# A change to a kernel

A Trainium2 kernel in raw Bass. Each change is traced through the code before it is run; then its result is given, and at the end why.

## The inputs

The reference program's inputs, by name, type and shape:

~~~text
x: float32 [16, 64, 512]
ctx_1024: float32 [16, 1601, 512]
L0_xattn_Wq1: float32 [512, 512]
L0_xattn_Wk1: float32 [512, 512]
L0_xattn_Wv1: float32 [512, 512]
L0_xattn_Wq2: float32 [512, 512]
L0_xattn_Wk2: float32 [512, 512]
L0_xattn_Wv2: float32 [512, 512]
L0_xattn_fc1_w: float32 [512, 512]
L0_xattn_fc1_b: float32 [512]
L0_xattn_fc2_w: float32 [512, 512]
L0_xattn_fc2_b: float32 [512]
L0_xattn_ln1_g: float32 [512]
L0_xattn_ln1_b: float32 [512]
L0_xattn_ln2_g: float32 [512]
L0_xattn_ln2_b: float32 [512]
L0_xattn_ln3_g: float32 [512]
L0_xattn_ln3_b: float32 [512]
L0_attn_W_in: float32 [1536, 512]
L0_attn_conv_w: float32 [768, 4]
L0_attn_conv_b: float32 [768]
L0_attn_W_gates: float32 [1536, 768]
L0_attn_b_gates: float32 [1536]
L0_attn_forget_base: float32 [768]
L0_attn_W_out: float32 [512, 768]
L0_ffn_gate_w: float32 [8, 512]
L0_ffn_gate_proj_w: float32 [8, 1024, 512]
L0_ffn_up_proj_w: float32 [8, 1024, 512]
L0_ffn_down_proj_w: float32 [8, 512, 1024]
~~~

## The kernel

This version passes the check below. Parts that the changes do not touch are left out, as marked.

~~~python
from contextlib import ExitStack
import concourse.bass as bass
from concourse import mybir
from concourse.alu_op_type import AluOpType as ALU
ACT = mybir.ActivationFunctionType
AX_X = mybir.AxisListType.X
F32 = mybir.dt.float32
U32 = mybir.dt.uint32
F32R = mybir.dt.float32r
I16 = mybir.dt.int16
P = 128
B, S, D = 16, 64, 512
T = B * S
NT = T // P
DC = D // P
SK = 1601
KT = SK // P
TAIL = SK - KT * P
KH = KT // 2
KA = KH * P + TAIL
HID = 768
HC = HID // P
NE, TOPK, FF = 8, 2, 1024
FC = FF // P
CAP = int(1.25 * T / NE)
SLOTS = TOPK * CAP
NS = -(-SLOTS // P)
RING, AHEAD = 4, 3
LAST = SLOTS - (NS - 1) * P
TRASH = NE * SLOTS
EPS = 1e-5
SCALE = float((D // 16) ** -0.5)
NEG = -1e38
FLOOR = -5e37
NATS = 3
PIECES = ((0, 512, 512), (512, KA - 512, KH * P - 512))
GROUPS = (((0, 1, 2, 3), 0), ((4, 5, KT), 512), ((6, 7, 8, 9), KA), ((10, 11), KA + 512))
ATANH_TERMS = 9
def dense_groups():
    g = [("m1", c) for c in range(DC)]
    g += [("t0", i) for i in range(NT)]
    g += [("gt", c, h) for h in range(2) for c in range(DC)]
    g += [("e", h) for h in range(2)]
    g += [("v", i) for i in range(NT)]
    g += [("len", h) for h in range(2)]
    g += [("m2", c) for c in range(DC)]
    g += [("pt", i) for i in range(NT)]
    g += [("z", i) for i in range(NT)]
    g += [("t1", i) for i in range(NT)]
    g += [("q", c, h) for h in range(2) for c in range(DC)]
    g += [("z2", i) for i in range(NT)]
    g += [("t2", i) for i in range(NT)]
    g += [("f1", c, h) for h in range(2) for c in range(DC)]
    g += [("f2", i) for i in range(NT)]
    g += [("t4", i) for i in range(NT)]
    g += [("xh", c, h) for c in range(HC) for h in range(2)]
    g += [("ga", c, h) for c in range(HC) for h in range(2)]
    g += [("fg", c, h) for c in range(HC) for h in range(2)]
    g += [("ig", c, h) for h in range(2) for c in range(HC)]
    g += [("wo", i) for i in range(NT)]
    g += [("t5", i) for i in range(NT)]
    g += [("lg",), ("rk",)]
    return g
def perceiver_program(nc, a, out):
    with ExitStack() as ctx:
        def sb(name, shape, dt=F32):
            return ctx.enter_context(nc.sbuf_tensor(name, shape, dt))
        def sem(name):
            return ctx.enter_context(nc.semaphore(name))
        ps = ctx.enter_context(nc.psum_tensor("ps", [P, 8, 512], F32))
# ... lines 71 to 73 left out
        def bank(*g):
            return ps[:, group_at[g][0], :]
        def wait_bank_free(pe, *g):
            k, use = group_at[g]
            if use:
                pe.wait_ge(evacuated[k], use)
        def wait_filled(eng, *g):
            eng.wait_ge(filled[group_at[g][0]], group_at[g][1] + 1)
        def wait_evacuated(eng, *g):
            eng.wait_ge(evacuated[group_at[g][0]], group_at[g][1] + 1)
        def signals_filled(ins, *g):
            ins.then_inc(filled[group_at[g][0]], 1)
        def signals_evacuated(ins, *g):
            ins.then_inc(evacuated[group_at[g][0]], 1)
        BIG = 39016
        base = -(-nc.sbuf_base // 32) * 32
        big = sb("big", [P, BIG])
        xr = sb("xr", [P, NT, D])
        hr = sb("hr", [P, NT, D])
        ident = sb("ident", [P, P])
# ... lines 94 to 131 left out
        s_work = sb("s_work", [P, 2, 12])
        def at(off, *shape):
            n = 1
            for x in shape:
                n *= x
            assert off + n <= BIG, (off, shape)
            v = big[:, off:off + n]
            if len(shape) == 2:
                v = v.rearrange("p (a b) -> p a b", b=shape[1])
            return v
        def rounded(name, off, *shape):
            n = 1
            for x in shape:
                n *= x
            assert off + n <= BIG, (off, shape)
            return nc.alloc_sbuf_tensor_at(name, [P, *shape], F32R, offset=base + 4 * off)
        HT = 34920
        hT = at(HT, DC, T)
        wq1T, wk1T, m1 = at(6656, DC, D), at(8704, DC, D), at(10752, DC, D)
        wq2T, wk2T, gT = at(12800, DC, D), at(14848, DC, D), at(27712, DC, T)
        wv1, sP, m2, vv = at(31808, DC, D), at(33856, NT, P), at(21504, DC, D), at(17408, NT, D)
        ne, pad, sT = at(6656, NT, P), at(7680, NT, P), at(8704, NT, P)
        own, cmask, kidx_self, sel = (at(16896 + k * P, P) for k in range(4))
        zeros = at(23552, D)
        CW = (KT + 1) * D
        nat = [at(o, KT + 1, D) for o in (0, CW, 17408)]
        qT = at(13312, DC, T)
        cTd = [at(24064 + j * 2 * SK, 2, SK) for j in range(2)]
        cTp = at(30468, 2, SK)
        es, kpad = at(33670, KA + 1), at(34504, KA + 1)
        pts, osb = at(35338, KH + 1, P), at(36234, D)
        wv2 = at(CW, DC, D)
        fc1, fc2, f1T = at(CW + 2048, DC, D), at(CW + 4096, DC, D), at(17408, DC, T)
        wout, wga, win, alp = at(0, HC, D), at(4096, HC, 2 * HID), at(27712, DC, 2 * HID), at(27712, HC, T)
        xhc, gel = at(13312, HC, T), at(19456, HC, T)
        bet = [at(o, T) for o in (25600, 26624, 33856, HT, HT + 1024, HT + 2048)]
        hflat = hr[:].rearrange("p i d -> p (i d)")
        raw = [hflat[:, j * T:(j + 1) * T] for j in range(2)]
        sgi = [hflat[:, 2 * T + j * 512:2 * T + (j + 1) * 512] for j in range(2)]
        UW = (2 * DC) * P + D
        wraw = [at(4096 + j * UW, UW) for j in range(RING)]
        wsplit = [[rounded(f"w{j}{part}", 13312 + (2 * j + part) * UW, UW) for part in range(2)] for j in range(RING)]
        sg = [at(25600 + j * SLOTS, SLOTS) for j in range(2)]
        hid = [at(26240 + j * SLOTS, SLOTS) for j in range(2)]
        hsplit = [rounded(f"hsplit{j}", 26880 + j * 2 * SLOTS, 2 * SLOTS) for j in range(2)]
        xsplit = [[rounded(f"x{j}{part}", 28800 + (2 * j + part) * DC * SLOTS, DC, SLOTS) for part in range(2)]
                  for j in range(2)]
        yg = [at(33920 + j * 2 * D, TOPK, D) for j in range(4)]
        ytail = at(38016, D)
        ye = [at(j * NS * D, NS, D) for j in range(2)]
        xe = [hflat[:, j * NS * D:(j + 1) * NS * D].rearrange("p (s d) -> p s d", d=D) for j in range(2)]
        xs = nc.dram_tensor("xs", (TRASH + TOPK * T, D), F32, kind="Internal").ap()
        ys = nc.dram_tensor("ys", (TRASH, D), F32, kind="Internal").ap()
        x_in = [sem(f"x_in{j}") for j in range(4)]
        consts_in, lnw_in, wq1_in, wq2_in, wv1_in = map(sem, ("consts_in", "lnw_in", "wq1_in", "wq2_in", "wv1_in"))
        wv2_in, fc_in, win_in, wga_in, wout_in = map(sem, ("wv2_in", "fc_in", "win_in", "wga_in", "wout_in"))
        zero_set, xs_zeroed, consts_set = sem("zero_set"), sem("xs_zeroed"), sem("consts_set")
        ln_stats, ln_mv, ln_veps, ln_rstd, ln_norm, ln_gain, ln_out = map(
            sem, ("ln_stats", "ln_mv", "ln_veps", "ln_rstd", "ln_norm", "ln_gain", "ln_out"))
        res_sum, res_half = sem("res_sum"), sem("res_half")
        sa_step, sa_cnt, sa_shift, sa_exp, sa_prob = map(sem, ("sa_step", "sa_cnt", "sa_shift", "sa_exp", "sa_prob"))
        nat_in = [sem(f"nat_in{k}") for k in range(NATS)]
        ct_in = [sem(f"ct_in{j}") for j in range(2)]
        ct_done = [sem(f"ct_done{s}") for s in range(2)]
        ct_evac = [sem(f"ct_evac{s}") for s in range(2)]
        pad_cleared, e_done, cnt_done, misc_done, misc_read = map(
            sem, ("pad_cleared", "e_done", "cnt_done", "misc_done", "misc_read"))
        len_step, shifted, bias_done, exp_done = map(sem, ("len_step", "shifted", "bias_done", "exp_done"))
        st_step, gap_done, factor_done, norm_done = map(sem, ("st_step", "gap_done", "factor_done", "norm_done"))
        pt_done = [sem(f"pt_done{s}") for s in range(2)]
        pt_evac = [sem(f"pt_evac{s}") for s in range(2)]
        pv_done, o_copied, o_done, o_evac = map(sem, ("pv_done", "o_copied", "o_done", "o_evac"))
        conv_step, conv_done, lac_step, lac_done = map(sem, ("conv_step", "conv_done", "lac_step", "lac_done"))
        alpha_done, square_done, alpha_reset, beta_done = map(sem, ("alpha_done", "square_done", "alpha_reset", "beta_done"))
# ... lines 206 to 217 left out
        LAC_STEPS = 2 + 3 + 2 + 2 * (ATANH_TERMS - 2) + 4
        block = ctx.enter_context(nc.Block())
        @block.sync
        def _(sp):
            def load(dst, src, signal):
                sp.dma_start(dst, src).then_inc(signal, 16)
            def weights(dst, src, signal):
                load(dst, src.rearrange("(c p) n -> p c n", p=P), signal)
# ... lines 226 to 229 left out
            for j in range(1, 4):
                load(xr[:, 2 * j:2 * j + 2, :], x_rows[:, 2 * j:2 * j + 2, :], x_in[j])
            for t, name in ((ident[:], "ident"), (own, "own"), (cmask, "cmask"), (kidx_self, "kidx_self"),
                            (sel, "sel"), (tri[:], "tri"), (ones[:], "ones"), (convw[:], "convw"), (fc1b[:], "fc1b"),
                            (convb[:], "convb"), (bgate[:], "bgate"), (fbase[:], "fbase"), (gwT[:], "gwT"),
                            (slot_at[:], "slot_at"), (eidx[:], "eidx"), (kidx[:], "kidx"),
                            (first_rows[:], "first_rows"), (swap[:], "swap"), (fold[:], "fold")):
                load(t, a[name], consts_in)
            weights(wv1, a["wv1"], wv1_in)
            weights(wq2T, a["wq2T"], wq2_in)
            weights(wk2T, a["wk2T"], wq2_in)
            load(lnw[:], a["lnw"].partition_broadcast(P), lnw_in)
            def load_context(n):
                k = n % NATS
                load(nat[k][:, 0:KT, :], a["ctx"][n, 0:KT * P, :].rearrange("(p k) d -> p k d", k=KT), nat_in[k])
                load(nat[k][0:TAIL, KT, :], a["ctx"][n, KT * P:SK, :], nat_in[k])
            def load_columns(n):
                load(cTd[n % 2], a["ctxT"][n], ct_in[n % 2])
            load_context(0)
            load_columns(0)
            for h in range(2):
                for c in range(DC):
                    wait_evacuated(sp, "q", c, h)
            sp.wait_ge(xs_zeroed, 16)
            load_context(1)
            load_columns(1)
            load_context(2)
            sp.wait_ge(e_done, 1)
            load_columns(2)
            for n in range(B - 3):
                sp.wait_ge(e_done, n + 2)
                load_columns(n + 3)
                sp.wait_ge(pv_done, n + 1)
                load_context(n + 3)
            sp.wait_ge(pv_done, B - 2)
            weights(wv2, a["wv2"], wv2_in)
            weights(fc1, a["fc1_w"], fc_in)
            weights(fc2, a["fc2_w"], fc_in)
            sp.wait_ge(pv_done, B)
            weights(win, a["w_inT"], win_in)
            weights(wout, a["w_outT"], wout_in)
            for i in range(NT):
                wait_filled(sp, "f2", i)
            weights(wga, a["w_gatesT"], wga_in)
            def load_unit(n, f, first=False):
                if not first:
                    sp.wait_ge(w_low, n * FC + (f - RING + 1))
                load(wraw[f % RING], a["w_units"][bass.ds(n * FC + f, 1), :, :].rearrange("o p w -> (o p) w"),
                     w_in[f % RING])
            def load_rows(n, j):
                rows = xs[bass.ds(n * SLOTS, SLOTS), :]
                load(xe[j][:, 0:NS - 1, :], rows[0:(NS - 1) * P, :].rearrange("(s p) d -> p s d", p=P), xe_in[j])
                load(xe[j][0:LAST, NS - 1, :], rows[(NS - 1) * P:SLOTS, :], xe_in[j])
            for c in range(HC):
                for h in range(2):
                    wait_filled(sp, "ig", c, h)
            for f in range(RING):
                load_unit(0, f, first=True)
            for i in range(NT):
                wait_filled(sp, "wo", i)
            sp.wait_ge(scattered, 16 * NT * TOPK)
            load_rows(0, 0)
            load_rows(1, 1)
            for f in range(RING, FC):
                load_unit(0, f)
            def expert_loads(n, j, last=False):
                for f in range(FC):
                    load_unit(n, f)
                    if f == 0 and not last:
                        sp.wait_ge(xt_done, n * NS)
                        load_rows(n + 1, 1 - j)
            with sp.Fori(0, NE // 2 - 1) as i:
# ... lines 302 to 305 left out
            for i in range(NT):
                sp.wait_ge(out_ready, i + 1)
                sp.dma_start(out_rows[:, i, :], xr[:, i, :]).then_inc(out_done, 16)
            sp.wait_ge(out_done, 16 * NT)
        @block.tensor
        def _(pe):
            def product(g, cols, pairs):
                wait_bank_free(pe, *g)
                for k, (lhsT, rhs) in enumerate(pairs):
                    mm = nc.tensor.matmul(bank(*g)[:, 0:cols], lhsT, rhs, start=(k == 0), stop=(k == len(pairs) - 1))
                signals_filled(mm, *g)
            def transpose_rows(g, rows):
                wait_bank_free(pe, *g)
                for c in range(DC):
                    mm = nc.tensor.transpose(bank(*g)[:, c * P:(c + 1) * P], rows[:, c * P:(c + 1) * P], ident[:])
                signals_filled(mm, *g)
            def tok(i):
                return slice(i * P, (i + 1) * P)
            def half(h):
                return slice(h * 512, (h + 1) * 512)
            pe.wait_ge(wq1_in, 32)
# ... lines 327 to 369 left out
                wait_evacuated(pe, "m2", c)
            for h in range(2):
                for i in range(4 * h, 4 * h + 4):
                    wait_evacuated(pe, "t1", i)
                for c in range(DC):
                    product(("q", c, h), 512, [(m2[:, d, tok(c)], hT[:, d, half(h)]) for d in range(DC)])
            for h in range(2):
                for c in range(DC):
                    wait_evacuated(pe, "q", c, h)
            def transpose_context(n):
                k = n % NATS
                pe.wait_ge(nat_in[k], 32 * (n // NATS + 1))
                for g, (tiles, _) in enumerate(GROUPS):
                    for side in range(2):
                        if 4 * n + g:
                            pe.wait_ge(ct_evac[side], 4 * n + g)
                        d = slice((2 + side) * P, (3 + side) * P)
                        for q, t in enumerate(tiles):
                            m = P if t < KT else TAIL
                            mm = nc.tensor.transpose(ps[:, side, q * P:q * P + m], nat[k][0:m, t, d], ident[0:m, 0:m])
                        mm.then_inc(ct_done[side], 1)
            def scores(n):
                pe.wait_ge(ct_in[n % 2], 16 * (n // 2 + 1))
                for side in range(2):
                    pe.wait_ge(ct_evac[side], 4 * n + 4)
                if n:
                    pe.wait_ge(shifted, n)
                else:
                    pe.wait_ge(pad_cleared, 1)
                for piece, (lo, *widths) in enumerate(PIECES):
                    for d in range(DC):
                        cT = cTd[n % 2] if d < 2 else cTp
                        for half in range(2):
                            col, w = half * KA + lo, widths[half]
                            mm = nc.tensor.matmul(ps[half * S:half * S + S, 2 + piece, 0:w], qT[:, d, n * S:(n + 1) * S],
                                                  cT[:, d % 2, col:col + w], start=(d == 0), stop=(d == DC - 1))
                mm.then_inc(e_done, 1)
            def transpose_probabilities(n):
                pe.wait_ge(exp_done, n + 1)
                for t in range(KH + 1):
                    m = P if t < KH else TAIL
                    mm = nc.tensor.transpose(ps[0:m, 4 + t // 4, (t % 4) * P:(t % 4 + 1) * P],
                                             es[:, t * P:t * P + m], ident[:])
                    if t == 3:
                        mm.then_inc(pt_done[0], 1)
                mm.then_inc(pt_done[1], 1)
            def values(n):
                k = n % NATS
                pe.wait_ge(pt_evac[0], n + 1)
                pe.wait_ge(pt_evac[1], 2 * n + 2)
                if n:
                    pe.wait_ge(o_copied, n)
                for t in range(KH):
                    for half in range(2):
                        mm = nc.tensor.matmul(ps[half * S:half * S + S, 6, :], pts[:, t, half * S:half * S + S],
                                              nat[k][:, half * KH + t, :], start=(t == 0), stop=(half == 1 and t == KH - 1))
                mm = nc.tensor.matmul(ps[0:S, 6, :], pts[0:TAIL, KH, 0:S], nat[k][0:TAIL, KT, :], start=False, stop=True)
                mm.then_inc(pv_done, 1)
            def transpose_output(n):
                pe.wait_ge(o_copied, n + 1)
                pe.wait_ge(misc_read, n + 2)
                for d in range(DC):
                    mm = nc.tensor.matmul(ps[:, 7, d * S:(d + 1) * S], osb[:, d * P:(d + 1) * P], fold[:],
                                          start=True, stop=True)
                mm.then_inc(o_done, 1)
            def exchange(n):
                if n >= 2:
                    pe.wait_ge(o_evac, n - 1)
                if n:
                    pe.wait_ge(misc_read, n)
                    mm = nc.tensor.matmul(ps[:, 7, 260:262], swap[:], s_stat[:, (n - 1) % 2, 0:2], start=True, stop=True)
                if n < B:
                    pe.wait_ge(cnt_done, n + 1)
                    mm = nc.tensor.matmul(ps[:, 7, 262:263], first_rows[:], s_cnt[:, n % 2:n % 2 + 1], start=True, stop=True)
                mm.then_inc(misc_done, 1)
            transpose_context(0)
            for n in range(B + 1):
                if n < B:
                    scores(n)
                if n:
                    transpose_probabilities(n - 1)
                if n >= 2:
                    transpose_output(n - 2)
                if n + 1 < B:
                    transpose_context(n + 1)
                exchange(n)
                if n:
                    values(n - 1)
            transpose_output(B - 1)
            pe.wait_ge(wv2_in, 16)
            pe.wait_ge(o_evac, B)
            for i in range(NT):
                product(("z2", i), 512, [(qT[:, d, tok(i)], wv2[:, d, :]) for d in range(DC)])
            for i in range(NT):
                pe.wait_ge(ln_out, NT + i + 1)
# ... lines 465 to 510 left out
            W = TOPK * NE
# ... lines 512 to 517 left out
            def slots(s):
                return P if s < NS - 1 else LAST
            def transpose_slots(n, j, s, first=False):
                if s == 0:
                    pe.wait_ge(xe_in[j], n["half"] * 32 + 32)
                if not (first and s == 0):
                    pe.wait_ge(xt_low, n["n"] * NS + s)
# ... lines 525 to 531 left out
                mm.then_inc(xt_done, 1)
            def gate_up(n, j, f, first=False):
                pe.wait_ge(w_low, n["n"] * FC + (f + 1))
                if f == 0:
# ... lines 536 to 538 left out
                for part in range(2):
# ... lines 540 to 545 left out
                    mm.then_inc(gu_done, 1)
            def down(n, f, first=False):
                pe.wait_ge(hid_low, n["n"] * (2 * FC) + (2 * f + 2))
                h, wh, wl = hsplit[f % 2], wsplit[f % RING][0][:, 2 * DC * P:UW], wsplit[f % RING][1][:, 2 * DC * P:UW]
# ... lines 550 to 558 left out
                mm.then_inc(down_done, 1)
            def expert(n, j, nxt, first=False, last=False):
                for f in range(FC):
                    if f < FC - 1:
                        gate_up(n, j, f + 1, first)
                    elif not last:
                        gate_up(nxt, 1 - j, 0)
                    down(n, f, first)
                    if f in (1, 3, 4) and not last:
                        transpose_slots(nxt, 1 - j, (f - 1 + 1) // 2)
            def nth(n, half):
                return {"n": n, "half": half}
            wait_evacuated(pe, "rk")
# ... lines 572 to 580 left out
        def _(act):
            def copy_out(dst, src_bank, g):
                wait_filled(act, *g)
                signals_evacuated(nc.scalar.copy(dst, src_bank), *g)
            def transposed_out(name, i):
                copy_out(hT[:, :, i * P:(i + 1) * P], bank(name, i).rearrange("p (c t) -> p c t", t=P), (name, i))
# ... lines 587 to 597 left out
            for h in range(2):
                act.wait_ge(sa_shift, h + 1)
                hs = slice(4 * h, 4 * h + 4)
                nc.scalar.activation(sP[:, hs, :], sP[:, hs, :], ACT.Exp, scale=SCALE).then_inc(sa_exp, 1)
            for c in range(2, DC):
                copy_out(m2[:, c, :], bank("m2", c), ("m2", c))
            for i in range(NT):
                copy_out(sT[:, i, :], bank("pt", i)[:, 0:P], ("pt", i))
            for i in range(NT):
                transposed_out("t1", i)
            for h in range(2):
                for c in range(DC):
                    copy_out(qT[:, c, h * 512:(h + 1) * 512], bank("q", c, h), ("q", c, h))
            def columns_out(n):
                for g, (tiles, col) in enumerate(GROUPS):
                    w = sum(P if t < KT else TAIL for t in tiles)
                    act.wait_ge(ct_done[0], 4 * n + g + 1)
                    nc.scalar.copy(cTp[:, 0, col:col + w], ps[:, 0, 0:w]).then_inc(ct_evac[0], 1)
            def probabilities_out(n):
                act.wait_ge(pt_done[1], n + 1)
                nc.scalar.copy(pts[:, 4:KH, :], ps[:, 5, 0:2 * P].rearrange("p (t q) -> p t q", q=P)).then_inc(pt_evac[1], 1)
                nc.scalar.copy(pts[0:TAIL, KH, :], ps[0:TAIL, 5, 2 * P:3 * P]).then_inc(pt_evac[1], 1)
            def output_out(n):
                act.wait_ge(o_done, n + 1)
                nc.scalar.copy(qT[:, :, n * S:(n + 1) * S],
                               ps[:, 7, 0:DC * S].rearrange("p (c q) -> p c q", q=S)).then_inc(o_evac, 1)
            def probabilities(n):
                j = n % 2
                act.wait_ge(bias_done, n + 1)
                nc.scalar.activation(es[:, 0:KA], es[:, 0:KA], ACT.Exp, bias=s_work[:, j, 0:1], scale=SCALE,
                                     accum_out=s_stat[:, j, 1:2]).then_inc(exp_done, 1)
            def factors(n):
                j = n % 2
                act.wait_ge(gap_done, n + 1)
                nc.scalar.activation(s_work[:, j, 4:6], s_work[:, j, 2:4], ACT.Exp, scale=SCALE).then_inc(factor_done, 1)
            def output_copy(n):
                j = n % 2
                act.wait_ge(norm_done, n + 1)
                act.wait_ge(pv_done, n + 1)
                nc.scalar.activation(osb, ps[:, 6, :], ACT.Copy, scale=s_work[:, j, 10:11]).then_inc(o_copied, 1)
            columns_out(0)
            for n in range(B + 1):
                if n:
                    probabilities_out(n - 1)
                if n >= 2:
                    output_out(n - 2)
                if n + 1 < B:
                    columns_out(n + 1)
                if n < B:
                    probabilities(n)
                if n:
                    factors(n - 1)
                    output_copy(n - 1)
            output_out(B - 1)
            for i in range(NT):
                transposed_out("t2", i)
            for h in range(2):
                for c in range(DC):
                    wait_filled(act, "f1", c, h)
                    signals_evacuated(nc.scalar.activation(f1T[:, c, h * 512:(h + 1) * 512], bank("f1", c, h),
                                                           ACT.Relu, bias=fc1b[:, c:c + 1]), "f1", c, h)
            act.wait_ge(lac_step, 2)
# ... lines 660 to 696 left out
            nc.scalar.activation(lg[:], lg[:], ACT.Exp).then_inc(rt_exp, 1)
            def split_high(n, f, first=False):
                act.wait_ge(w_in[f % RING], n * (16 * FC // RING) + (16 * (f // RING) + 16))
                if not first:
                    act.wait_ge(down_done, n * FC + (f - RING + 1))
                nc.scalar.copy(wsplit[f % RING][0][:], wraw[f % RING]).then_inc(w_high, 1)
            def slots_out(n, j, s):
                m = P if s < NS - 1 else LAST
                act.wait_ge(xt_done, n * NS + (s + 1))
                nc.scalar.copy(xsplit[j][0][:, :, s * P:s * P + m],
                               ps[:, 7, 0:DC * m].rearrange("p (c m) -> p c m", m=m)).then_inc(xt_high, 1)
            def tail_out(n, first=False):
                act.wait_ge(down_done, n * FC + FC)
                if not first:
                    act.wait_ge(y_evac, n * NS)
                nc.scalar.copy(ytail[0:LAST, :], ps[LAST:P, 4 + NS - 1, :]).then_inc(tail_high, 1)
            def expert(n, j, first=False, last=False, second=False):
                for f in range(FC):
                    act.wait_ge(gu_done, n * (2 * FC) + (2 * f + 1))
                    if not (first and f < 2):
                        act.wait_ge(hid_done, n * FC + (f - 1))
                    nc.scalar.activation(sg[f % 2], ps[:, f % 2, 0:SLOTS], ACT.Silu).then_inc(silu_done, 1)
                    act.wait_ge(hid_done, n * FC + (f + 1))
                    if not (first and f < 2):
                        act.wait_ge(down_done, n * FC + (f - 1))
                    nc.scalar.copy(hsplit[f % 2][:, 0:SLOTS], hid[f % 2]).then_inc(hid_high, 1)
                    if f == 0 and not first:
                        tail_out(n - 1, second)
# ... lines 725 to 743 left out
        def _(dve):
            V = nc.vector
            def norm_stats(L, i, src):
                n = L * NT + i + 1
                V.bn_stats(stats[:, i, :], src).then_inc(ln_stats, 1)
                dve.wait_ge(ln_stats, n)
                V.bn_aggr(mv[:, i, :], stats[:, i, :]).then_inc(ln_mv, 1)
            def norm_apply(L, i, src):
                dve.wait_ge(ln_rstd, L * NT + i + 1)
                V.tensor_scalar(hr[:, i, :], src, mv[:, i, 0:1], rstd[:, i:i + 1],
                                ALU.subtract, ALU.mult).then_inc(ln_norm, 1)
            def bc(col):
                return col.unsqueeze(2).to_broadcast([P, 4, P])
            def mask4(m):
                return m.unsqueeze(1).to_broadcast([P, 4, P])
# ... lines 759 to 767 left out
            def chained(ins):
                steps[0] += 1
                ins.then_inc(sa_step, 1)
                dve.wait_ge(sa_step, steps[0])
# ... lines 772 to 797 left out
            def residual(name, i, into):
                wait_filled(dve, name, i)
                ins = V.tensor_tensor(into, into, bank(name, i), ALU.add)
                signals_evacuated(ins, name, i)
                wait_evacuated(dve, name, i)
            for i in range(NT):
                residual("z", i, hr[:, i, :])
                norm_stats(1, i, hr[:, i, :])
                if i:
                    norm_apply(1, i - 1, hr[:, i - 1, :])
            norm_apply(1, NT - 1, hr[:, NT - 1, :])
            for h in range(2):
                for c in range(DC):
                    wait_evacuated(dve, "q", c, h)
            V.memset(ps[S:P, 3, PIECES[1][2]:PIECES[1][1]], 0.0).then_inc(pad_cleared, 1)
            e_cols = ps[:, 2:4, :].rearrange("p b k -> p (b k)")[:, 0:KA]
            def columns_out(n):
                for g, (tiles, col) in enumerate(GROUPS):
                    w = sum(P if t < KT else TAIL for t in tiles)
                    dve.wait_ge(ct_done[1], 4 * n + g + 1)
                    V.tensor_copy(cTp[:, 1, col:col + w], ps[:, 1, 0:w]).then_inc(ct_evac[1], 1)
            def count_keys(n):
                dve.wait_ge(e_done, n + 1)
                V.tensor_scalar(kpad[:, 0:KA], e_cols, 0.0, None, ALU.not_equal,
                                ALU.add, accum_out=s_cnt[:, n % 2:n % 2 + 1]).then_inc(cnt_done, 1)
            def probabilities_out(n):
                dve.wait_ge(pt_done[0], n + 1)
                V.tensor_copy(pts[:, 0:4, :], ps[:, 4, :].rearrange("p (t q) -> p t q", q=P)).then_inc(pt_evac[0], 1)
            def exchanged(n):
                dve.wait_ge(misc_done, n + 1)
                lo, hi = (0 if n else 2), (3 if n < B else 2)
                V.tensor_copy(s_stat[:, (n + 1) % 2, 2 + lo:2 + hi], ps[:, 7, 260 + lo:260 + hi]).then_inc(misc_read, 1)
                dve.wait_ge(misc_read, n + 1)
            def shift(n):
                j = n % 2
                length, c = s_stat[:, (n + 1) % 2, 4:5], s_work
                V.reciprocal(c[:, j, 11:12], length).then_inc(len_step, 1)
                V.tensor_scalar(kpad[:, 0:KA], kidx[:, 0:KA], length, NEG, ALU.is_ge, ALU.mult).then_inc(len_step, 1)
                dve.wait_ge(len_step, 3 * n + 2)
                V.tensor_tensor(c[:, j, 11:12], c[:, j, 11:12], length, ALU.mult).then_inc(len_step, 1)
                if n:
                    dve.wait_ge(pt_done[1], n)
                V.tensor_tensor_reduce(es[:, 0:KA], e_cols, kpad[:, 0:KA], 1.0, FLOOR, ALU.add, ALU.max,
                                       s_stat[:, j, 0:1]).then_inc(shifted, 1)
                dve.wait_ge(shifted, n + 1)
                V.tensor_scalar(c[:, j, 0:1], s_stat[:, j, 0:1], -SCALE, None, ALU.mult).then_inc(bias_done, 1)
# ... lines 844 to 851 left out
                V.tensor_tensor(c[:, j, 6:8], c[:, j, 4:6], sums, ALU.mult).then_inc(st_step, 1)
                dve.wait_ge(st_step, 4 * n + 2)
                V.tensor_tensor(c[:, j, 8:9], c[:, j, 6:7], c[:, j, 7:8], ALU.add).then_inc(st_step, 1)
                dve.wait_ge(st_step, 4 * n + 3)
                V.reciprocal(c[:, j, 9:10], c[:, j, 8:9]).then_inc(st_step, 1)
                dve.wait_ge(st_step, 4 * n + 4)
                dve.wait_ge(len_step, 3 * n + 3)
                V.scalar_tensor_tensor(c[:, j, 10:11], c[:, j, 9:10], c[:, j, 11:12], c[:, j, 4:5],
                                       ALU.mult, ALU.mult).then_inc(norm_done, 1)
            columns_out(0)
            for n in range(B + 1):
                if n:
                    probabilities_out(n - 1)
                if n < B:
                    count_keys(n)
                if n + 1 < B:
                    columns_out(n + 1)
                exchanged(n)
                if n < B:
                    shift(n)
                if n:
                    normaliser(n - 1)
            dve.wait_ge(lnw_in, 16)
            for i in range(NT):
                residual("z2", i, hr[:, i, :])
                norm_stats(2, i, hr[:, i, :])
# ... lines 878 to 881 left out
            def lac_chained(ins):
                lsteps[0] += 1
                ins.then_inc(lac_step, 1)
                dve.wait_ge(lac_step, lsteps[0])
# ... lines 886 to 921 left out
            for c in range(HC):
# ... lines 923 to 928 left out
                for k in range(3):
                    back = 3 - k
                    dve.wait_ge(conv_step, 3 * c + k + 1)
                    V.scalar_tensor_tensor(dst[:, :, back:S], src[:, :, 0:S - back], convw[:, c, k:k + 1],
                                           dst[:, :, back:S], ALU.mult, ALU.add)\
                        .then_inc(conv_step if k < 2 else conv_done, 1)
            for c in range(HC):
                dve.wait_ge(alpha_done, c + 1)
# ... lines 937 to 961 left out
            def rt_chained(ins):
                rsteps[0] += 1
                ins.then_inc(rt_step, 1)
                dve.wait_ge(rt_step, rsteps[0])
            def over_e(col, n=NT):
                return col.unsqueeze(2).to_broadcast([P, n, NE])
            wait_filled(dve, "lg")
# ... lines 969 to 1003 left out
            V.tensor_copy(gath[:], rt[:, 6, :]).then_inc(idx_done, 1)
            def split_low(n, f, first=False):
                dve.wait_ge(w_high, n * FC + (f + 1))
                V.tensor_tensor(wsplit[f % RING][1][:], wraw[f % RING], wsplit[f % RING][0][:].bitcast(F32),
                                ALU.subtract).then_inc(w_low, 1)
            def slots_low(n, j, s):
                m = P if s < NS - 1 else LAST
                dve.wait_ge(xt_high, n * NS + (s + 1))
                V.tensor_tensor(xsplit[j][1][:, :, s * P:s * P + m], ps[:, 7, 0:DC * m].rearrange("p (c m) -> p c m", m=m),
                                xsplit[j][0][:, :, s * P:s * P + m].bitcast(F32), ALU.subtract).then_inc(xt_low, 1)
            def results_out(n, j, half):
                dve.wait_ge(down_done, n * FC + FC)
                if half is not None:
                    dve.wait_ge(y_out[j], half * 32)
                for s in range(NS - 1):
                    V.tensor_copy(ye[j][:, s, :], ps[:, 4 + s, :]).then_inc(y_evac, 1)
                dve.wait_ge(tail_high, n + 1)
                V.tensor_tensor(ye[j][0:LAST, NS - 1, :], ps[0:LAST, 4 + NS - 1, :], ytail[0:LAST, :],
                                ALU.add).then_inc(y_evac, 1)
            def expert(n, j, half=None, first=False, last=False):
                for f in range(FC):
                    dve.wait_ge(gu_done, n * (2 * FC) + (2 * f + 2))
                    dve.wait_ge(silu_done, n * FC + (f + 1))
                    if not (first and f < 2):
                        dve.wait_ge(hid_low, n * (2 * FC) + (2 * f - 2))
                    V.tensor_tensor(hid[f % 2], sg[f % 2], ps[:, 2 + f % 2, 0:SLOTS], ALU.mult).then_inc(hid_done, 1)
                    dve.wait_ge(hid_high, n * FC + (f + 1))
                    h = hsplit[f % 2]
# ... lines 1032 to 1052 left out
            for i in range(NT):
                dve.wait_ge(yg_in[i % 4], 32 * (i // 4 + 1))
                for k in range(TOPK):
                    V.scalar_tensor_tensor(xr[:, i, :], yg[i % 4][:, k, :], rt[:, 1, TOPK * i + k:TOPK * i + k + 1],
                                           xr[:, i, :], ALU.mult, ALU.add).then_inc(mix_step if k == 0 else out_ready, 1)
                    if k == 0:
                        dve.wait_ge(mix_step, i + 1)
        @block.gpsimd
        def _(pool):
            G = nc.gpsimd
# ... lines 1063 to 1066 left out
            pool.dma_start(xs[0:TRASH, :].rearrange("(r p) d -> p r d", p=P),
                           zeros.unsqueeze(1).to_broadcast([P, TRASH // P, D])).then_inc(xs_zeroed, 16)
            pool.wait_ge(consts_set, 2)
            def norm_scale(L, i):
                n = L * NT + i + 1
                pool.wait_ge(ln_mv, n)
                G.tensor_scalar(veps[:, i:i + 1], mv[:, i, 1:2], EPS, None, ALU.add).then_inc(ln_veps, 1)
                pool.wait_ge(ln_veps, n)
                G.tensor_tensor(rstd[:, i:i + 1], veps[:, i:i + 1], consts[:, 0:1], ALU.pow).then_inc(ln_rstd, 1)
            def gain_and_bias(L, i):
                w = 2 * (L - 1)
                pool.wait_ge(ln_norm, L * NT + i + 1)
                G.tensor_tensor(hr[:, i, :], hr[:, i, :], lnw[:, w, :], ALU.mult).then_inc(ln_gain, 1)
                pool.wait_ge(ln_gain, (L - 1) * NT + i + 1)
                G.tensor_tensor(hr[:, i, :], hr[:, i, :], lnw[:, w + 1, :], ALU.add).then_inc(ln_out, 1)
            def norms(L, gained):
                for i in range(NT):
                    norm_scale(L, i)
                    if gained and i:
                        gain_and_bias(L, i - 1)
                if gained:
                    gain_and_bias(L, NT - 1)
# ... lines 1089 to 1096 left out
            pool.wait_ge(ln_norm, 6 * NT)
            pool.wait_ge(xs_zeroed, 16)
            for i in range(NT):
                for k in range(TOPK):
                    G.indirect_dma_start(xs, bass.IndirectOffsetOnAxis(scat[:, TOPK * i + k:TOPK * i + k + 1], 0),
                                         hr[:, i, :], None).then_inc(scattered, 16)
            def store(n, j):
                pool.wait_ge(y_evac, n * NS + NS)
                rows = ys[bass.ds(n * SLOTS, SLOTS), :]
                pool.dma_start(rows[0:(NS - 1) * P, :].rearrange("(s p) d -> p s d", p=P),
                               ye[j][:, 0:NS - 1, :]).then_inc(y_out[j], 16)
                pool.dma_start(rows[(NS - 1) * P:SLOTS, :], ye[j][0:LAST, NS - 1, :]).then_inc(y_out[j], 16)
# ... lines 1109 to 1120 left out
_OUT = "out"
def kernel(**inputs):
# ... lines 1123 to 1127 left out
    def cols(w, n):
        return np.ascontiguousarray(w.reshape(n, P).T)
# ... lines 1130 to 1138 left out
    columns = np.concatenate([keys_a, keys_b])
    arrays = {
# ... lines 1141 to 1148 left out
        "bgate": cols(v["L0_attn_b_gates"], 2 * HC), "fbase": cols(v["L0_attn_forget_base"], HC),
        "gwT": v["L0_ffn_gate_w"].T.reshape(DC, P, NE).transpose(1, 0, 2),
        "w_units": np.concatenate(
            [w.reshape(NE, FC, P, DC, P).transpose(0, 1, 4, 3, 2).reshape(NE * FC, P, DC * P)
             for w in (v["L0_ffn_gate_proj_w"], v["L0_ffn_up_proj_w"])]
            + [v["L0_ffn_down_proj_w"].transpose(0, 2, 1).reshape(NE * FC, P, D)], axis=2),
        "ident": np.eye(P, dtype=f), "own": same.astype(f),
        "cmask": np.where(same & (keys <= rows), f(0), f(NEG)), "kidx_self": np.broadcast_to(keys % S, (P, P)).astype(f),
        "sel": (rows == (keys // S) * S).astype(f), "tri": (rows <= keys).astype(f), "ones": np.ones((P, P), f),
        "slot_at": np.stack([np.broadcast_to(CAP * k_of - 1, (P, NT, TOPK)), TRASH + T * k_of + t_of], 1)
        .reshape(P, 2, NT * TOPK).astype(f),
        "eidx": np.broadcast_to(np.arange(NE), (P, NT * TOPK, NE)).astype(f),
        "kidx": np.repeat(kidx, S, axis=0).astype(np.int16),
        "ctxT": v["ctx_1024"][:, columns, 0:2 * P].reshape(B, SK, 2, P).transpose(0, 3, 2, 1).reshape(B, P, 2 * SK),
        "first_rows": np.broadcast_to(rows % S == 0, (P, P)).astype(f), "swap": (rows == (keys + S) % P).astype(f),
        "fold": (rows % S == np.arange(S)[None, :]).astype(f),
    }
    arrays = {k: np.ascontiguousarray(x) for k, x in arrays.items()}
    nc = bacc.Bacc("TRN2", target_bir_lowering=False, num_devices=1)
    a = {k: nc.dram_tensor("in_" + k, x.shape, mybir.dt.from_np(x.dtype), kind="ExternalInput").ap() for k, x in arrays.items()}
    out = nc.dram_tensor(_OUT, (T, D), F32, kind="ExternalOutput").ap()
    perceiver_program(nc, a, out)
    r = run(nc, [{"in_" + k: x for k, x in arrays.items()}], core_ids=[0])
    return r.results[0][_OUT].reshape(B, S, D)
~~~

## The check

Each version is built for the chip and then run in the instruction-level simulator with its race detector on. The run must end, and the outputs must be finite and agree with the reference within bounds. A version can fail by a data race, a semaphore race, a deadlock, NaN or inf, wrong values, a read of memory that it has not written, or a refusal by the build. The simulator fills memory that was never written with NaN and refuses most reads of bytes that still belong to an earlier tile.

## Change 1, to the kernel above

~~~diff
--- before.py
+++ after.py
@@ -32,9 +32,7 @@
 SCALE = float((D // 16) ** -0.5)
 NEG = -1e38
 FLOOR = -5e37
-NATS = 3
 PIECES = ((0, 512, 512), (512, KA - 512, KH * P - 512))
-GROUPS = (((0, 1, 2, 3), 0), ((4, 5, KT), 512), ((6, 7, 8, 9), KA), ((10, 11), KA + 512))
 ATANH_TERMS = 9
 def dense_groups():
     g = [("m1", c) for c in range(DC)]
@@ -154,14 +152,13 @@
         own, cmask, kidx_self, sel = (at(16896 + k * P, P) for k in range(4))
         zeros = at(23552, D)
         CW = (KT + 1) * D
-        nat = [at(o, KT + 1, D) for o in (0, CW, 17408)]
+        nat = [at(j * CW, KT + 1, D) for j in range(2)]
         qT = at(13312, DC, T)
-        cTd = [at(24064 + j * 2 * SK, 2, SK) for j in range(2)]
-        cTp = at(30468, 2, SK)
+        cT = [at(o, DC, SK) for o in (23812, 17408)]
         es, kpad = at(33670, KA + 1), at(34504, KA + 1)
         pts, osb = at(35338, KH + 1, P), at(36234, D)
-        wv2 = at(CW, DC, D)
-        fc1, fc2, f1T = at(CW + 2048, DC, D), at(CW + 4096, DC, D), at(17408, DC, T)
+        wv2 = at(17408, DC, D)
+        fc1, fc2, f1T = at(19456, DC, D), at(21504, DC, D), at(23552, DC, T)
         wout, wga, win, alp = at(0, HC, D), at(4096, HC, 2 * HID), at(27712, DC, 2 * HID), at(27712, HC, T)
         xhc, gel = at(13312, HC, T), at(19456, HC, T)
         bet = [at(o, T) for o in (25600, 26624, 33856, HT, HT + 1024, HT + 2048)]
@@ -190,10 +187,8 @@
             sem, ("ln_stats", "ln_mv", "ln_veps", "ln_rstd", "ln_norm", "ln_gain", "ln_out"))
         res_sum, res_half = sem("res_sum"), sem("res_half")
         sa_step, sa_cnt, sa_shift, sa_exp, sa_prob = map(sem, ("sa_step", "sa_cnt", "sa_shift", "sa_exp", "sa_prob"))
-        nat_in = [sem(f"nat_in{k}") for k in range(NATS)]
+        nat_in = [sem(f"nat_in{j}") for j in range(2)]
         ct_in = [sem(f"ct_in{j}") for j in range(2)]
-        ct_done = [sem(f"ct_done{s}") for s in range(2)]
-        ct_evac = [sem(f"ct_evac{s}") for s in range(2)]
         pad_cleared, e_done, cnt_done, misc_done, misc_read = map(
             sem, ("pad_cleared", "e_done", "cnt_done", "misc_done", "misc_read"))
         len_step, shifted, bias_done, exp_done = map(sem, ("len_step", "shifted", "bias_done", "exp_done"))
@@ -240,28 +235,27 @@
             weights(wk2T, a["wk2T"], wq2_in)
             load(lnw[:], a["lnw"].partition_broadcast(P), lnw_in)
             def load_context(n):
-                k = n % NATS
-                load(nat[k][:, 0:KT, :], a["ctx"][n, 0:KT * P, :].rearrange("(p k) d -> p k d", k=KT), nat_in[k])
-                load(nat[k][0:TAIL, KT, :], a["ctx"][n, KT * P:SK, :], nat_in[k])
+                j = n % 2
+                load(nat[j][:, 0:KT, :], a["ctx"][n, 0:KT * P, :].rearrange("(p k) d -> p k d", k=KT), nat_in[j])
+                load(nat[j][0:TAIL, KT, :], a["ctx"][n, KT * P:SK, :], nat_in[j])
             def load_columns(n):
-                load(cTd[n % 2], a["ctxT"][n], ct_in[n % 2])
+                load(cT[n % 2], a["ctxT"][n].rearrange("p (c k) -> p c k", c=DC), ct_in[n % 2])
             load_context(0)
+            for h in range(2):
+                wait_filled(sp, "e", h)
             load_columns(0)
             for h in range(2):
                 for c in range(DC):
                     wait_evacuated(sp, "q", c, h)
             sp.wait_ge(xs_zeroed, 16)
+            load_columns(1)
             load_context(1)
-            load_columns(1)
-            load_context(2)
-            sp.wait_ge(e_done, 1)
-            load_columns(2)
-            for n in range(B - 3):
-                sp.wait_ge(e_done, n + 2)
-                load_columns(n + 3)
+            for n in range(B - 2):
+                sp.wait_ge(e_done, n + 1)
+                load_columns(n + 2)
                 sp.wait_ge(pv_done, n + 1)
-                load_context(n + 3)
-            sp.wait_ge(pv_done, B - 2)
+                load_context(n + 2)
+            sp.wait_ge(e_done, B)
             weights(wv2, a["wv2"], wv2_in)
             weights(fc1, a["fc1_w"], fc_in)
             weights(fc2, a["fc2_w"], fc_in)
@@ -376,33 +370,18 @@
             for h in range(2):
                 for c in range(DC):
                     wait_evacuated(pe, "q", c, h)
-            def transpose_context(n):
-                k = n % NATS
-                pe.wait_ge(nat_in[k], 32 * (n // NATS + 1))
-                for g, (tiles, _) in enumerate(GROUPS):
-                    for side in range(2):
-                        if 4 * n + g:
-                            pe.wait_ge(ct_evac[side], 4 * n + g)
-                        d = slice((2 + side) * P, (3 + side) * P)
-                        for q, t in enumerate(tiles):
-                            m = P if t < KT else TAIL
-                            mm = nc.tensor.transpose(ps[:, side, q * P:q * P + m], nat[k][0:m, t, d], ident[0:m, 0:m])
-                        mm.then_inc(ct_done[side], 1)
             def scores(n):
                 pe.wait_ge(ct_in[n % 2], 16 * (n // 2 + 1))
-                for side in range(2):
-                    pe.wait_ge(ct_evac[side], 4 * n + 4)
                 if n:
                     pe.wait_ge(shifted, n)
                 else:
                     pe.wait_ge(pad_cleared, 1)
                 for piece, (lo, *widths) in enumerate(PIECES):
                     for d in range(DC):
-                        cT = cTd[n % 2] if d < 2 else cTp
                         for half in range(2):
                             col, w = half * KA + lo, widths[half]
                             mm = nc.tensor.matmul(ps[half * S:half * S + S, 2 + piece, 0:w], qT[:, d, n * S:(n + 1) * S],
-                                                  cT[:, d % 2, col:col + w], start=(d == 0), stop=(d == DC - 1))
+                                                  cT[n % 2][:, d, col:col + w], start=(d == 0), stop=(d == DC - 1))
                 mm.then_inc(e_done, 1)
             def transpose_probabilities(n):
                 pe.wait_ge(exp_done, n + 1)
@@ -414,7 +393,8 @@
                         mm.then_inc(pt_done[0], 1)
                 mm.then_inc(pt_done[1], 1)
             def values(n):
-                k = n % NATS
+                j = n % 2
+                pe.wait_ge(nat_in[j], 32 * (n // 2 + 1))
                 pe.wait_ge(pt_evac[0], n + 1)
                 pe.wait_ge(pt_evac[1], 2 * n + 2)
                 if n:
@@ -422,8 +402,8 @@
                 for t in range(KH):
                     for half in range(2):
                         mm = nc.tensor.matmul(ps[half * S:half * S + S, 6, :], pts[:, t, half * S:half * S + S],
-                                              nat[k][:, half * KH + t, :], start=(t == 0), stop=(half == 1 and t == KH - 1))
-                mm = nc.tensor.matmul(ps[0:S, 6, :], pts[0:TAIL, KH, 0:S], nat[k][0:TAIL, KT, :], start=False, stop=True)
+                                              nat[j][:, half * KH + t, :], start=(t == 0), stop=(half == 1 and t == KH - 1))
+                mm = nc.tensor.matmul(ps[0:S, 6, :], pts[0:TAIL, KH, 0:S], nat[j][0:TAIL, KT, :], start=False, stop=True)
                 mm.then_inc(pv_done, 1)
             def transpose_output(n):
                 pe.wait_ge(o_copied, n + 1)
@@ -442,7 +422,6 @@
                     pe.wait_ge(cnt_done, n + 1)
                     mm = nc.tensor.matmul(ps[:, 7, 262:263], first_rows[:], s_cnt[:, n % 2:n % 2 + 1], start=True, stop=True)
                 mm.then_inc(misc_done, 1)
-            transpose_context(0)
             for n in range(B + 1):
                 if n < B:
                     scores(n)
@@ -450,8 +429,6 @@
                     transpose_probabilities(n - 1)
                 if n >= 2:
                     transpose_output(n - 2)
-                if n + 1 < B:
-                    transpose_context(n + 1)
                 exchange(n)
                 if n:
                     values(n - 1)
@@ -608,11 +585,6 @@
             for h in range(2):
                 for c in range(DC):
                     copy_out(qT[:, c, h * 512:(h + 1) * 512], bank("q", c, h), ("q", c, h))
-            def columns_out(n):
-                for g, (tiles, col) in enumerate(GROUPS):
-                    w = sum(P if t < KT else TAIL for t in tiles)
-                    act.wait_ge(ct_done[0], 4 * n + g + 1)
-                    nc.scalar.copy(cTp[:, 0, col:col + w], ps[:, 0, 0:w]).then_inc(ct_evac[0], 1)
             def probabilities_out(n):
                 act.wait_ge(pt_done[1], n + 1)
                 nc.scalar.copy(pts[:, 4:KH, :], ps[:, 5, 0:2 * P].rearrange("p (t q) -> p t q", q=P)).then_inc(pt_evac[1], 1)
@@ -635,14 +607,11 @@
                 act.wait_ge(norm_done, n + 1)
                 act.wait_ge(pv_done, n + 1)
                 nc.scalar.activation(osb, ps[:, 6, :], ACT.Copy, scale=s_work[:, j, 10:11]).then_inc(o_copied, 1)
-            columns_out(0)
             for n in range(B + 1):
                 if n:
                     probabilities_out(n - 1)
                 if n >= 2:
                     output_out(n - 2)
-                if n + 1 < B:
-                    columns_out(n + 1)
                 if n < B:
                     probabilities(n)
                 if n:
@@ -811,11 +780,6 @@
                     wait_evacuated(dve, "q", c, h)
             V.memset(ps[S:P, 3, PIECES[1][2]:PIECES[1][1]], 0.0).then_inc(pad_cleared, 1)
             e_cols = ps[:, 2:4, :].rearrange("p b k -> p (b k)")[:, 0:KA]
-            def columns_out(n):
-                for g, (tiles, col) in enumerate(GROUPS):
-                    w = sum(P if t < KT else TAIL for t in tiles)
-                    dve.wait_ge(ct_done[1], 4 * n + g + 1)
-                    V.tensor_copy(cTp[:, 1, col:col + w], ps[:, 1, 0:w]).then_inc(ct_evac[1], 1)
             def count_keys(n):
                 dve.wait_ge(e_done, n + 1)
                 V.tensor_scalar(kpad[:, 0:KA], e_cols, 0.0, None, ALU.not_equal,
@@ -858,14 +822,11 @@
                 dve.wait_ge(len_step, 3 * n + 3)
                 V.scalar_tensor_tensor(c[:, j, 10:11], c[:, j, 9:10], c[:, j, 11:12], c[:, j, 4:5],
                                        ALU.mult, ALU.mult).then_inc(norm_done, 1)
-            columns_out(0)
             for n in range(B + 1):
                 if n:
                     probabilities_out(n - 1)
                 if n < B:
                     count_keys(n)
-                if n + 1 < B:
-                    columns_out(n + 1)
                 exchanged(n)
                 if n < B:
                     shift(n)
@@ -1159,7 +1120,7 @@
         .reshape(P, 2, NT * TOPK).astype(f),
         "eidx": np.broadcast_to(np.arange(NE), (P, NT * TOPK, NE)).astype(f),
         "kidx": np.repeat(kidx, S, axis=0).astype(np.int16),
-        "ctxT": v["ctx_1024"][:, columns, 0:2 * P].reshape(B, SK, 2, P).transpose(0, 3, 2, 1).reshape(B, P, 2 * SK),
+        "ctxT": v["ctx_1024"][:, columns, :].reshape(B, SK, DC, P).transpose(0, 3, 2, 1).reshape(B, P, DC * SK),
         "first_rows": np.broadcast_to(rows % S == 0, (P, P)).astype(f), "swap": (rows == (keys + S) % P).astype(f),
         "fold": (rows % S == np.arange(S)[None, :]).astype(f),
     }
~~~

### Trace

1. Hunks in the diff's order.
- Constants: `NATS` and `GROUPS` are removed.
- Layout: `nat` has 2 buffers. `cT` has 2 buffers of DC*SK words. `cTd` and `cTp` are gone. `wv2`, `fc1`, `fc2` and `f1T` move.
- Semaphores: `nat_in` has 2 entries; `ct_done` and `ct_evac` are removed.
- SP: `load_context` and `load_columns` use index n % 2. There is a new wait on group `e` before `load_columns(0)`. The prologue and loop are reordered, and the final wait is now `e_done` B.
- PE: `transpose_context` is removed, `scores` reads only `cT`, and `values` waits on `nat_in`.
- ACT and DVE: both `columns_out` are removed with their calls.
- Host: `ctxT` carries all four chunks.

2. Numbers. KT=12, TAIL=65, KH=6, KA=833, CW=6656, DC*SK=6404. In words of `big`:
- nat[0] 0..6656, nat[1] 6656..13312, qT 13312..17408.
- cT[0] 23812..30216, cT[1] 17408..23812.
- es 33670..34504, kpad 34504..35338.
- wv2 17408..19456, fc1 19456..21504, fc2 21504..23552, f1T 23552..27648.
Everything fits below 39016, and cT[0] ends before es. The space assertions in `at` hold.

3. Does `ctxT` still match its reader? The host reshape gives (B, SK, DC, P), transposed to (B, P, DC, SK), so row p holds c*SK+k. The load views it as "p (c k)", and PE reads `cT[n % 2][:, d, col:col+w]`. The largest column is 833+512+256 = 1601, the exact end. Column order is still `columns`, and the destination shape [128, 4, 1601] matches the source. Values agree.

4. Are the `ct_in` counts sound? Columns 0 and 1 raise ct_in[0] and ct_in[1] to 16. `scores(0)` waits for 16. Columns 2 are issued after `e_done` 1, and `scores(2)` waits for 32. At n=15 the wait is 16*8 = 128 on ct_in[1], which receives loads 1,3,...,15, eight in all. The SP loop runs n=0..13, so the last load is 15. Each buffer is overwritten only after the scores that read it completed.

5. Are the `nat_in` counts sound? Each context gives two increments of 16. `values(0)` waits for 32, `values(2)` for 64, and `values(15)` for 256. Context n+2 waits for `pv_done` n+1, which is the last read of nat[n % 2]. The TAIL slot is read only at partitions 0:65, which are loaded. No unwritten byte is read.

6. Removed waits. `scores` lost the `ct_evac` waits, which protected `cTp` and banks 0 and 1; neither has a loop user now. `values` used to be covered by the transpose's `nat_in` wait, and its own wait replaces that. The score-bank reuse wait `shifted` n remains, as does `pad_cleared` for n=0. PE needs no other wait from the removed block.

7. Could the new `wait_filled(sp, "e", h)` deadlock? Input, constants, wq and wv1 loads are issued before it, and context 0 as well. The e groups come before q in the dense order and need none of the delayed loads in the printed code. Full producer lines for e are left out, but nothing printed points back to columns 0. The `e_done` B wait is met by `scores(15)`, whose columns have been issued. No cycle is found.

8. Do the moved late buffers collide? wv2, fc1 and fc2 cover 17408..23552, inside cT[1], last read by `scores(15)`. `sp.wait_ge(e_done, B)` closes that, since B=16 is its increment. f1T touches both cT buffers and is written after group f1, which PE fills after all scores; matmuls complete in program order by the Trainium skill's TensorE page. xhc and gel lie over wv2, fc1, fc2 and part of f1T, and xh and ga follow f2 on PE. bet[0:2] at 25600..27648 now overlies f1T. Its writers are left out, so the point is not counted; alp overlies win, which places that stage after the xh and ga products.

9. What did columns 0 and 1 cover before their first load? For cT[1], vv 17408..21504 and m2 21504..23552 are old users. Its load comes after all q groups are evacuated, and q products follow z on PE, so both are finished. For cT[0], gT at 27712..31808 overlaps 27712..30216; the new wait on e stands for its PE reader.

10. Is anything else inside 23812..30216? `zeros = at(23552, D)` covers 23552..24064. The overlap with cT[0] is 23812..24064, that is 252 words on each partition. In the version before, cTd[0] started exactly at 24064, and nat[2], which did cover zeros, was loaded after `sp.wait_ge(xs_zeroed, 16)`.

11. Who reads zeros? Pool issues `pool.dma_start(xs[0:TRASH, :]..., zeros.unsqueeze(1).to_broadcast([P, TRASH // P, D])).then_inc(xs_zeroed, 16)`. With TRASH = 2560, each partition's zeros row is read 20 times. Its completion is known only at `xs_zeroed` 16. The new SP order is context 0, e filled, columns 0, q evacuated, then `sp.wait_ge(xs_zeroed, 16)`. The write of cT[0] is issued before that wait.

12. Does the e chain imply that the DMA ended? Pool goes on to `pool.wait_ge(consts_set, 2)` and the norm work after issuing; its printed next wait on `xs_zeroed` stands before the scatter, much later. So the chain from Pool through ln_rstd to PE and e shows at most that the DMA was issued. The Trainium skill's DMA page says that nothing orders DMAs across the 16 engines and that the completion semaphore is the ordering an author has. Columns 1 also touch zeros, at 23552..23812, but come after the wait. The pair left open is the zeros read against the columns 0 write. The left-out SP, PE, ACT and DVE lines show no `xs_zeroed` wait that can be relied on.

13. Weighing. Counts, shapes, buffer rotation and late weights close. The open place is met early: `load_columns(0)` may write context columns over zeros while the Pool DMA still reads them. Wrong zero rows in `xs` would be a secondary effect; the detector should report the unordered pair first. The forecast is a data race in SBUF between these two DMAs, with some doubt for an unseen wait.

Verdict before the run: it fails with a data race (chance of passing: 21 in 100).

### Result

The version failed with a data race.

~~~text
RaceCondition: Single-core race (core 0)
WRITE(big) without proper synchronization with prior op READ(big) that updates xs_zeroed to 16, but this WRITE only waited on xs_zeroed >= 0. Both are SDMA packets (numbered per (queue, engine) ring, over the whole run, in the order their producers registered them): prior is packets on SWDGE queue 0 (qPoolDynamic) engines 0,1,2,3,4,5,6,7,8,9,10,11,12,13,14,15 (#0 on engine 0); current is packets on HWDGE queue of SP (qSPDynamicHW) engines 0,1,2,3,4,5,6,7,8,9,10,11,12,13,14,15 (#31 on engine 0): different DMA queues, and nothing but a waited semaphore orders packets across queues. Remedy: wait  [cut]
Prior Instruction I-6795 :  PL DMACopy wait:S[zero_set]>=1 out=[dt.float32@xs_set:[[512, 128], [65536, 20], [1, 512]]] in=[dt.float32@big_set+23552:[[39016, 128], [0, 20], [1, 512]]] queue=qPoolDynamic mode=Copy oob_is_err=True cce_op=AluOpType.bypass single_packet=False ant_dge_precooked=False  update:S[xs_zeroed]+=16
Current Instruction I-99 :  SP DMACopy wait:S[filled5]>=3 out=[dt.float32@big_set+23812:[[39016, 128], [1, 6404]]] in=[dt.float32@in_ctxT_set:[[6404, 128], [1, 6404]]] queue=qSPDynamicHW mode=Copy oob_is_err=True cce_op=AluOpType.bypass single_packet=False ant_dge_precooked=True  update:S[ct_in0]+=16
~~~

## Trying a fix

Steps 10 to 12 found this fault: the SP write at `big_set+23812` is `load_columns(0)`, the Pool read at `big_set+23552` is the `zeros` DMA, and `xs_zeroed >= 0` is the late wait. That wait must precede the load; the later `zeros` overlap, columns 1, stays covered.

~~~diff
--- before.py
+++ after.py
@@ -244,9 +244,9 @@
             for h in range(2):
                 wait_filled(sp, "e", h)
+            sp.wait_ge(xs_zeroed, 16)
             load_columns(0)
             for h in range(2):
                 for c in range(DC):
                     wait_evacuated(sp, "q", c, h)
-            sp.wait_ge(xs_zeroed, 16)
             load_columns(1)
             load_context(1)
~~~

SP now observes the full `xs_zeroed` count before either column load can touch `zeros`, and both contexts keep their ordering. Pool issues that DMA after `zero_set` without any printed dependence on columns 0, so a deadlock is unlikely. The counts and the space total do not change. What remains is a second fault that the early stop hid, most likely around `f1T` and `bet[0:2]`, whose writers are left out; a pass is expected. Chance of passing: 85 in 100.

The patched version passed the check.

The run confirms that the wait on `xs_zeroed` before `load_columns(0)` closes the race; the patched version was not run on a chip. It cures the fault and gives up the overlap of the columns 0 load with the zero fill. Starting `cT[0]` at 24064, ending at 30468, would also clear `zeros` for columns 0, untried. The try's guess at a second fault around `f1T` and `bet[0:2]` was not borne out in this run. Only the writers of `bet` are left out: the ACT activation that writes `f1T` is printed.

## Why change 1 failed

The Trainium skill's DMA page gives the rule: nothing orders DMAs across the 16 engines, and the completion semaphore is the ordering an author has. Before the change, `cTd[0]` began just past `zeros`, and the load into `nat[2]` came after the wait. The hazard is real on a chip, where late reads could put context values into `xs`. Whether the timing allows that was not run, and harm to the output rests on left-out lines.

The trace in hindsight. The forecast was right. Steps 10 to 12 decided it: the 252-word overlap, the misplaced wait, and the point that the e chain shows the issue of the Pool DMA but not its end. Recounted: 17408 + 6404 = 23812, 23812 + 6404 = 30216, 24064 - 23812 = 252, TRASH = 8 * 320 = 2560 with 20 reads per partition, and 16 * 8 = 128 on ct_in[1].

Step 12 left room for an unseen `xs_zeroed` wait; the message settles that. Steps 7 and 8 rested partly on left-out lines for the e producers and the `bet` and `alp` writers. The pass of the patched version shows no fault there in the simulator.

To carry over. When a relayout moves a DMA destination or a load moves ahead of a wait, intersect its new byte range with every range that an earlier DMA may still be reading or writing, and order the load after that DMA's completion semaphore, by a wait of its own or through a chain that holds one. Within one ring a write already comes after an earlier packet's read; across queues or engines nothing gives that order. A chain that proves the earlier DMA was issued does not prove it finished.
